# A change to a kernel

A Trainium2 kernel in Tile for eight cores. Each change is traced through the code before it is run; then its result is given, and at the end why.

## The reference

~~~python
import numpy as np
import jax
import jax.numpy as jnp
def _softmax(x, axis=-1):
    return jax.nn.softmax(x, axis=axis)
def _gelu(x):
    return jax.nn.gelu(x, approximate=True)
def _silu(x):
    return jax.nn.silu(x)
def _sigmoid(x):
    return jax.nn.sigmoid(x)
def _layernorm(x, axis=-1, eps=1e-05):
    m = jnp.mean(x, axis=axis, keepdims=True)
    v = jnp.var(x, axis=axis, keepdims=True)
    return (x - m) / jnp.sqrt(v + eps)
def _scatter_add(tgt, idx, src, axis=0):
    return tgt.at[idx].add(src)
def _segment_sum(src, seg, n):
    return jax.ops.segment_sum(src, seg, n)
kernel_name = 'mk_adaln_d1_jaxref_r8_ed8d82'
def setup_float32(seed: int=0):
    np.random.seed(seed)
    _w = jnp.asarray
    def _L0_attn_setup():
        import math
        import jax, jax.numpy as jnp
        import numpy as np
        B, T, E, H = (2, 256, 256, 16)
        D = E // H
        def _alibi_slopes(n):
            start = 2.0 ** (-2.0 ** (-(math.log2(n) - 3)))
            return np.array([start * start ** i for i in range(n)], dtype=np.float32)
        key = jax.random.key(0)
        ks = jax.random.split(key, 5)
        w_scale = 0.02
        return {'x': jax.random.normal(ks[0], (B, T, E), dtype=jnp.float32), 'Wq': jax.random.normal(ks[1], (E, E), dtype=jnp.float32) * w_scale, 'bq': jnp.zeros((E,), jnp.float32), 'Wk': jax.random.normal(ks[2], (E, E), dtype=jnp.float32) * w_scale, 'bk': jnp.zeros((E,), jnp.float32), 'Wv': jax.random.normal(ks[3], (E, E), dtype=jnp.float32) * w_scale, 'bv': jnp.zeros((E,), jnp.float32), 'Wo': jax.random.normal(ks[4], (E, E), dtype=jnp.float32) * w_scale, 'bo': jnp.zeros((E,), jnp.float32), 'slopes': jnp.asarray(_alibi_slopes(H))}
    _L0_attn_in = _L0_attn_setup()
    def _L0_ffn_setup():
        import jax, jax.numpy as jnp
        import numpy as np
        TOP_K = 4
        NUM_EXPERTS = 16
        key = jax.random.key(0)
        ks = jax.random.split(key, 6)
        B, S, H, I, E = (2, 128, 256, 224, NUM_EXPERTS)
        return {'x': jax.random.normal(ks[0], (B, S, H), dtype=jnp.float32), 'router_w': jax.random.normal(ks[1], (E, H), dtype=jnp.float32) * 0.02, 'expert_bias': jnp.zeros((E,), dtype=jnp.float32), 'gate_proj': jax.random.normal(ks[2], (E, H, I), dtype=jnp.float32) * 0.02, 'up_proj': jax.random.normal(ks[3], (E, H, I), dtype=jnp.float32) * 0.02, 'down_proj': jax.random.normal(ks[4], (E, I, H), dtype=jnp.float32) * 0.02}
    _L0_ffn_in = _L0_ffn_setup()
    _L0_c = _w((lambda *s: np.random.randn(*s).astype(np.float32) * 0.05)(1, 256))
    _L0_wmod = _w((lambda *s: np.random.randn(*s).astype(np.float32) * 0.05)(256, 6 * 256) * 256 ** (-0.5))
    _d = {'L0_attn_x': _L0_attn_in['x'], 'L0_attn_Wq': _L0_attn_in['Wq'], 'L0_attn_bq': _L0_attn_in['bq'], 'L0_attn_Wk': _L0_attn_in['Wk'], 'L0_attn_bk': _L0_attn_in['bk'], 'L0_attn_Wv': _L0_attn_in['Wv'], 'L0_attn_bv': _L0_attn_in['bv'], 'L0_attn_Wo': _L0_attn_in['Wo'], 'L0_attn_bo': _L0_attn_in['bo'], 'L0_attn_slopes': _L0_attn_in['slopes'], 'L0_ffn_router_w': _L0_ffn_in['router_w'], 'L0_ffn_expert_bias': _L0_ffn_in['expert_bias'], 'L0_ffn_gate_proj': _L0_ffn_in['gate_proj'], 'L0_ffn_up_proj': _L0_ffn_in['up_proj'], 'L0_ffn_down_proj': _L0_ffn_in['down_proj'], 'L0_c': _L0_c, 'L0_wmod': _L0_wmod}
    _x0 = _d['L0_attn_x']
    _d['L0_attn_x'] = jax.random.normal(jax.random.fold_in(jax.random.key(0), 1), (1, 1024, 256), dtype=_x0.dtype)
    del _x0
    return _d
def reference_float32(L0_attn_x, L0_attn_Wq, L0_attn_bq, L0_attn_Wk, L0_attn_bk, L0_attn_Wv, L0_attn_bv, L0_attn_Wo, L0_attn_bo, L0_attn_slopes, L0_ffn_router_w, L0_ffn_expert_bias, L0_ffn_gate_proj, L0_ffn_up_proj, L0_ffn_down_proj, L0_c, L0_wmod):
    def _L0_attn_ref(x, Wq, bq, Wk, bk, Wv, bv, Wo, bo, slopes):
        import math
        import jax, jax.numpy as jnp
        import numpy as np
        B, T, E, H = (2, 256, 256, 16)
        D = E // H
        def _alibi_slopes(n):
            start = 2.0 ** (-2.0 ** (-(math.log2(n) - 3)))
            return np.array([start * start ** i for i in range(n)], dtype=np.float32)
        b, t, e = x.shape
        h, d = (H, e // H)
        scaling = d ** (-0.5)
        q = (jnp.einsum('bte,fe->btf', x, Wq) + bq) * scaling
        k = jnp.einsum('bte,fe->btf', x, Wk) + bk
        v = jnp.einsum('bte,fe->btf', x, Wv) + bv
        q = q.reshape(b, t, h, d)
        k = k.reshape(b, t, h, d)
        v = v.reshape(b, t, h, d)
        scores = jnp.einsum('bihd,bjhd->bhij', q, k)
        pos = jnp.arange(t)
        alibi = -jnp.abs(pos[None, :] - pos[:, None]).astype(scores.dtype)
        scores = scores + slopes[:, None, None] * alibi
        probs = jax.nn.softmax(scores.astype(jnp.float32), axis=-1).astype(scores.dtype)
        out = jnp.einsum('bhij,bjhd->bihd', probs, v).reshape(b, t, e)
        return jnp.einsum('bte,fe->btf', out, Wo) + bo
    def _L0_ffn_ref(x, router_w, expert_bias, gate_proj, up_proj, down_proj):
        import jax, jax.numpy as jnp
        import numpy as np
        TOP_K = 4
        NUM_EXPERTS = 16
        logits = jnp.einsum('bsh,eh->bse', x, router_w) + expert_bias
        scores = jax.nn.softmax(logits, axis=-1)
        top_w, top_idx = jax.lax.top_k(scores, TOP_K)
        top_w = top_w / jnp.sum(top_w, axis=-1, keepdims=True)
        g = jnp.einsum('bsh,khe->bske', x, gate_proj)
        u = jnp.einsum('bsh,khe->bske', x, up_proj)
        act = jax.nn.silu(g) * u
        out = jnp.einsum('bske,keh->bskh', act, down_proj)
        sel = jnp.take_along_axis(out, top_idx[..., None], axis=2)
        return jnp.sum(sel * top_w[..., None], axis=2)
    x = L0_attn_x
    mod = (_silu(L0_c) @ L0_wmod).reshape(L0_c.shape[0], 6, 1, -1)
    sa, ca, ga, sb, cb, gb = (mod[:, 0], mod[:, 1], mod[:, 2], mod[:, 3], mod[:, 4], mod[:, 5])
    ga = (2 * (ga >= 0) - 1) * jnp.maximum(jnp.abs(ga), 0.25)
    gb = (2 * (gb >= 0) - 1) * jnp.maximum(jnp.abs(gb), 0.25)
    h = _layernorm(x, axis=-1) * (1 + ca) + sa
    x = x + ga * _L0_attn_ref(h, L0_attn_Wq, L0_attn_bq, L0_attn_Wk, L0_attn_bk, L0_attn_Wv, L0_attn_bv, L0_attn_Wo, L0_attn_bo, L0_attn_slopes)
    h = _layernorm(x, axis=-1) * (1 + cb) + sb
    x = x + gb * _L0_ffn_ref(h, L0_ffn_router_w, L0_ffn_expert_bias, L0_ffn_gate_proj, L0_ffn_up_proj, L0_ffn_down_proj)
    return x
_drawn_inputs = setup_float32
def setup_float32(seed=0):
    import zlib
    import numpy as np
    out = dict(_drawn_inputs(seed))
    spreads = {'L0_attn_bq': (0.0, 0.8),
     'L0_attn_bk': (0.0, 0.8),
     'L0_attn_bv': (0.0, 0.8),
     'L0_attn_bo': (0.0, 0.331),
     'L0_ffn_expert_bias': (0.0, 0.8)}
    factors = {'L0_attn_Wq': 8.0,
     'L0_attn_Wk': 8.0,
     'L0_attn_Wv': 8.0,
     'L0_attn_Wo': 6.051,
     'L0_attn_slopes': 8.0,
     'L0_ffn_router_w': 8.0,
     'L0_ffn_gate_proj': 8.0,
     'L0_ffn_up_proj': 8.0,
     'L0_ffn_down_proj': 8.0}
    for name, (base, spread) in spreads.items():
        noise = np.random.default_rng([zlib.crc32(name.encode()), seed]).standard_normal(out[name].shape)
        drawn = base * np.exp(spread * noise) if base else spread * noise
        out[name] = jnp.asarray(drawn.astype(out[name].dtype))
    for name, factor in factors.items():
        out[name] = (out[name] * factor).astype(out[name].dtype)
    return out
def setup_inputs():
    return {k: jnp.asarray(v).astype(jnp.bfloat16) for k, v in setup_float32(0).items()}
def reference(**inputs):
    out = reference_float32(**{k: v.astype(jnp.float32) for k, v in inputs.items()})
    return jax.tree.map(lambda v: v.astype(jnp.bfloat16), out)
~~~

## The kernel

This version passes the check below.

~~~python
import contextlib
import numpy as np
import concourse.bass as bass
from concourse import mybir
from concourse.replica_groups import get_cc_xor_peer_info
BF = mybir.dt.bfloat16
F32 = mybir.dt.float32
HF = mybir.dt.float16
ACT = mybir.ActivationFunctionType
ALU = mybir.AluOpType
SHIFT = 54.0
Z_LO, Z_HI = 1e-32, 1e34
def input_shard_spec():
    return {}
def _tables():
    p = np.arange(128)
    ident = np.eye(128, dtype=np.float32)
    above = -2.0 * np.maximum(p[None, :] - p[:, None], 0).astype(np.float32)
    d = p % 32
    gm = np.zeros((128, 128), np.float32)
    cs = np.zeros((128, 4), np.float32)
    for h in range(16):
        gm[h, (h % 4) * 32:(h % 4) * 32 + 32] = 1.0
        cs[h, h // 4] = 1.0
    sg = np.where((d >= 16) & (d <= 18), -1.0, 1.0)[:, None]
    cst = np.concatenate([ident, gm, cs, above, sg, sg], axis=1).astype(np.float16)
    mk = np.zeros((8, 128, 3, 128), np.float32)
    lo = np.arange(128, dtype=np.float32)
    for pid in range(8):
        for k in range(2):
            jb = pid ^ k
            s = 1.0 if jb <= pid else -1.0
            mk[pid, d < 16, k, :] = 1.0
            mk[pid, d == 16, k, :] = s
            mk[pid, d == 17, k, :] = s * jb * 128.0
            mk[pid, d == 18, k, :] = s * lo
            mk[pid, d == 19, k, :] = 1.0
        mk[pid, d < 16, 2, :] = 1.0
        mk[pid, d == 16, 2, :] = -4.0 * (128 * pid + lo)
        mk[pid, (d == 17) | (d == 18), 2, :] = 4.0
        mk[pid, d == 19, 2, :] = -4.0 * SHIFT
    return cst, mk.reshape(8 * 128, 384).astype(np.float16)
def kernel(tc, ins, outs):
    nc = tc.nc
    out = outs[0]
    V, S, G, T = nc.vector, nc.scalar, nc.gpsimd, nc.tensor
    x = ins["L0_attn_x"]
    cst_np, mk_np = _tables()
    cst_d = nc.inline_tensor(cst_np, name="cst_tab")
    mk_d = nc.inline_tensor(mk_np, name="mk_tab")
    es = contextlib.ExitStack()
    sb = es.enter_context(tc.sbuf_pool(name="sb", bufs=1))
    pp = es.enter_context(tc.psum_pool(name="pp", bufs=1))
    Sb = [pp.tile([128, 2, 512], F32, name=f"S{i}") for i in range(2)]
    Ob = [pp.tile([128, 512], F32, name=f"O{i}") for i in range(2)]
    Pj = [pp.tile([128, 512], F32, name=f"J{i}")[:] for i in range(2)]
    rot = {"j": 0, "s": 0, "p": 0}
    def nxt(key, lst):
        rot[key] += 1
        return lst[rot[key] % len(lst)]
    def st(shape, dt, name):
        return sb.tile(shape, dt, name=name)
    xt = [st([128, 256], BF, f"xt{k}") for k in range(2)]
    ccol = st([128, 2], BF, "ccol")
    wm = st([128, 2, 1536], BF, "wm")
    cst = st([128, 390], HF, "cst")
    mk = st([128, 384], HF, "mk")
    wqn = st([128, 2, 256], BF, "wqn")
    wkn = st([128, 2, 256], BF, "wkn")
    wvn = st([128, 2, 256], BF, "wvn")
    won = st([128, 2, 256], BF, "won")
    gk = st([16, 2, 32], BF, "gk")
    slbc = st([128, 16], BF, "slbc")
    ebbc = st([128, 16], BF, "ebbc")
    bvb = st([128, 2], BF, "bvb")
    bvc = st([128, 2], F32, "bvc")
    boc = st([128, 2], BF, "boc")
    rwn = st([16, 256], BF, "rwn")
    wgu = st([128, 4, 2, 2, 896], BF, "wgu")
    wdn = st([128, 4, 7, 256], BF, "wdn")
    junk = st([128, 512], HF, "junk")
    es.enter_context(tc.manual_schedule(engines={mybir.EngineType.PE, mybir.EngineType.Activation,
                                                 mybir.EngineType.DVE, mybir.EngineType.SP,
                                                 mybir.EngineType.Pool}))
    S.preload_act_table_set("natural_log_exp_and_others")
    V.memset(gk[:], 0.0)
    V.memset(gk[:, 0, 17:20], 1.0)
    V.memset(gk[:, 1, 16:20], 1.0)
    V.memset(junk[:], 0.0)
    WkT = st([128, 2, 16, 32], BF, "WkT")
    WqT = st([128, 2, 16, 32], BF, "WqT")
    QBD = st([128, 4, 4, 128], HF, "QBD")
    kv0 = st([128, 2, 784], HF, "kv0")
    kvr = [st([128, 784], HF, f"kv{k}") for k in range(1, 8)]
    eps = st([128, 1], F32, "eps")
    V.memset(eps[:], 1e-5)
    V.memset(WkT[:], 0.0)
    V.memset(WqT[:], 0.0)
    V.memset(kv0[:, :, 512:784].rearrange("p i (h d) -> p i h d", d=17)[:, :, :, 16:17], 1.0)
    V.memset(kvr[0][:, 512:784].rearrange("p (h d) -> p h d", d=17)[:, :, 16:17], 1.0)
    wm_d = ins["L0_wmod"][:, :].rearrange("(p k) f -> p k f", k=2)
    def wn(ap):
        return ap.rearrange("(m p) e -> p m e", p=128)
    nc.sync.dma_start(out=ccol[:], in_=ins["L0_c"][0, :].rearrange("(p k) -> p k", k=2))
    wm_d = ins["L0_wmod"][:, :].rearrange("(p k) f -> p k f", k=2)
    def wn(ap):
        return ap.rearrange("(m p) e -> p m e", p=128)
    nc.scalar.dma_start(out=cst[:], in_=cst_d[:, :])
    nc.scalar.dma_start(out=wkn[:], in_=wn(ins["L0_attn_Wk"][:, :]))
    nc.scalar.dma_start(out=wqn[:], in_=wn(ins["L0_attn_Wq"][:, :]))
    nc.scalar.dma_start(out=wvn[:], in_=wn(ins["L0_attn_Wv"][:, :]))
    nc.sync.dma_start(out=wm[:, :, 0:512], in_=wm_d[:, :, 0:512])
    pid_s = nc.sync.partition_id()
    def ldx(k):
        off = (pid_s if k == 0 else (pid_s + 9 - 2 * (pid_s % 2)) % 8) * 128
        nc.sync.dma_start(out=xt[k][:], in_=x[0, bass.ds(off, 128), :])
    ldx(0)
    nc.sync.dma_start(out=mk[:], in_=mk_d[bass.ds(pid_s * 128, 128), :])
    ldx(1)
    nc.sync.dma_start(out=wm[:, :, 512:1536], in_=wm_d[:, :, 512:1536])
    nc.sync.dma_start(out=won[:], in_=wn(ins["L0_attn_Wo"][:, :]))
    nc.sync.dma_start(out=rwn[:], in_=ins["L0_ffn_router_w"][:, :])
    with nc.allow_non_contiguous_dma("small bias vectors"):
        sl = ins["L0_attn_slopes"][:]
        G.dma_start(out=gk[:, 0, 16:17], in_=sl.rearrange("(h o) -> h o", o=1))
        G.dma_start(out=gk[:, 0, 0:16], in_=ins["L0_attn_bk"][:].rearrange("(h d) -> h d", d=16))
        G.dma_start(out=gk[:, 1, 0:16], in_=ins["L0_attn_bq"][:].rearrange("(h d) -> h d", d=16))
        G.dma_start(out=slbc[:], in_=sl.partition_broadcast(128))
    gp, up, dp = ins["L0_ffn_gate_proj"], ins["L0_ffn_up_proj"], ins["L0_ffn_down_proj"]
    dpf = dp[:, :, :].rearrange("e i h -> (e i) h").rearrange("(g p c) h -> p g c h", p=128, c=7)
    def load_gu(g, gu, k):
        nc.sync.dma_start(out=wgu[:, g, gu, k].rearrange("p (e i) -> p e i", i=224),
                          in_=(gp, up)[gu][4 * g:4 * g + 4].rearrange("e (p k) i -> k p e i", k=2)[k])
    load_gu(0, 0, 0)
    load_gu(0, 0, 1)
    ident = cst[:, 0:128]
    gmk = cst[0:16, 128:256]
    csl = cst[0:16, 256:260]
    above = cst[:, 260:388]
    sgn = cst[:, 388:389]
    mq = mk[:, 256:384]
    def warm(n, cols=512, bank=None):
        for _ in range(n):
            T.matmul((Sb[0][:, 0] if bank is None else bank)[:, 0:cols], lhsT=junk[:, 0:128], rhs=junk[:, 0:cols], start=True, stop=True)
    identb_t = st([128, 128], BF, "identb")
    mv = st([128, 2, 2], F32, "mv")
    rstd = st([128, 2], F32, "rstd")
    xh = [st([128, 256], HF, f"xh{k}") for k in range(2)]
    hT = [st([128, 2, 128], HF, f"hT{k}") for k in range(2)]
    Mq4 = st([128, 4, 128], HF, "Mq4")
    bst = [st([128, 6], F32, f"bst{i}") for i in range(2)]
    def ln_stats(k):
        V.bn_stats(out=bst[k][:], in_=xt[k][:])
        V.bn_aggr(out=mv[:, k], in_=bst[k][:])
    def ln_rstd(a, b):
        S.activation(out=rstd[:, a:b], in_=mv[:, a:b, 1], func=ACT.Ln, bias=eps[:])
        S.activation(out=rstd[:, a:b], in_=rstd[:, a:b], func=ACT.Exp, scale=-0.5)
    def ln_norm(k):
        V.tensor_scalar(out=xh[k][:], in0=xt[k][:], scalar1=mv[:, k, 0:1], scalar2=rstd[:, k:k + 1],
                        op0=ALU.subtract, op1=ALU.mult)
    ce = st([128, 2], F32, "ce")
    sc = st([128, 2], F32, "sc")
    shl = st([128, 2, 2], BF, "shl")
    mod = st([128, 12], F32, "mod")
    mhl = st([128, 12, 2], F32, "mhl")
    wmv = wm[:].rearrange("p k (s u) -> p k s u", u=256)
    def modpart(lo, hi):
        mp = nxt("j", Pj)[:, 0:24].rearrange("p (a b) -> p a b", b=2)
        for ch in range(lo, hi):
            s, h = ch // 2, ch % 2
            for k in range(2):
                if s in (3, 4):
                    lw = wmv[:, k, s].rearrange("p (q two) -> p two q", two=2)[:, h]
                else:
                    lw = wmv[:, k, s, h * 128:(h + 1) * 128]
                T.matmul(mp[:, ch, :], lhsT=lw, rhs=shl[:, k, :], start=(ch == lo and k == 0),
                         stop=(ch == hi - 1 and k == 1), skip_group_check=True)
        V.tensor_copy(out=mhl[:, lo:hi], in_=mp[:, lo:hi])
        V.tensor_tensor(out=mod[:, lo:hi], in0=mhl[:, lo:hi, 0], in1=mhl[:, lo:hi, 1], op=ALU.add)
    def wtrans(src, dt=BF, bank=None):
        ps = (nxt("j", Pj) if bank is None else bank).bitcast(dt)[:, 0:512].rearrange("p (k m f) -> p k m f", k=2, m=2)
        for kk in range(2):
            for m in range(2):
                T.transpose(ps[:, kk, m, :], src[:, m, kk * 128:(kk + 1) * 128],
                            identb_t[:] if dt == BF else ident)
        return ps
    def padview(ps):
        return ps.rearrange("p k m (h d) -> p k (m h) d", d=16)
    gl = st([16, 2, 4, 32], HF, "gl")
    acol = st([128, 2, 4], F32, "acol")
    def fr_trans(b):
        ps = nxt("j", Pj).bitcast(HF)[:, 0:256].rearrange("p (k t) -> p k t", k=2)
        for kk in range(2):
            T.transpose(ps[:, kk], xh[b][:, kk * 128:(kk + 1) * 128], ident)
        return ps
    def fr_mod(b, ps):
        for kk in range(2):
            V.tensor_scalar(out=hT[b][:, kk], in0=ps[:, kk], scalar1=mod[:, 2 + kk:3 + kk],
                            scalar2=mod[:, kk:kk + 1], op0=ALU.mult, op1=ALU.add)
    WkTf = WkT[:].rearrange("p k h d -> p k (h d)")
    WqTf = WqT[:].rearrange("p k h d -> p k (h d)")
    WvT = st([128, 2, 256], BF, "WvT")
    def KT(b):
        return (kv0[:, 0] if b == 0 else kvr[b - 1][:])[:, 0:512].rearrange("p (c t) -> p c t", c=4)
    def Va(b):
        return (kv0[:, 0] if b == 0 else kvr[b - 1][:])[:, 512:784].rearrange("p (h d) -> p h d", d=17)
    def fr_k_mm(b, half):
        ps = nxt("j", Pj)[:, 0:256].rearrange("p (a t) -> p a t", a=2)
        for c2 in range(2):
            cc = 2 * half + c2
            for kk in range(2):
                T.matmul(ps[:, c2], lhsT=WkTf[:, kk, cc * 128:(cc + 1) * 128], rhs=hT[b][:, kk],
                         start=(kk == 0), stop=(kk == 1))
        return ps
    def fr_k_ev(b, half, ps):
        for c2 in range(2):
            cc = 2 * half + c2
            V.scalar_tensor_tensor(out=KT(b)[:, cc], in0=mk[:, b * 128:(b + 1) * 128],
                                   scalar=acol[:, 0, cc:cc + 1], in1=ps[:, c2], op0=ALU.mult, op1=ALU.add)
    qps = [Ob[i][:, 0:256].rearrange("p (a t) -> p a t", a=2) for i in range(2)]
    def fr_q_mm(half):
        for cc in range(2 * half, 2 * half + 2):
            qp = qps[half][:, cc - 2 * half]
            T.matmul(qp, lhsT=ident, rhs=Mq4[:, cc], start=True, stop=False)
            for kk in range(2):
                T.matmul(qp, lhsT=WqTf[:, kk, cc * 128:(cc + 1) * 128], rhs=hT[0][:, kk],
                         start=False, stop=(kk == 1))
    def fr_q_ev(half, r, eng):
        h2_ = slice(2 * half, 2 * half + 2)
        rs = slice(32 * r, 32 * r + 32)
        if eng is V:
            V.tensor_scalar(out=QBD[rs, h2_, r], in0=qps[half][rs], scalar1=0.25, scalar2=None, op0=ALU.mult)
        else:
            S.activation(out=QBD[rs, h2_, r], in_=qps[half][rs], func=ACT.Copy, scale=0.25)
    def fr_v_mm(b, bank=None):
        ps = (nxt("j", Pj) if bank is None else bank)[:, 0:256]
        for kk in range(2):
            T.matmul(ps, lhsT=hT[b][:, kk], rhs=WvT[:, kk], start=(kk == 0), stop=(kk == 1))
        return ps.rearrange("p (h d) -> p h d", d=16)
    def fr_v_ev(b, src):
        if b == 0:
            for i in range(2):
                S.activation(out=kv0[:, i, 512:784].rearrange("p (h d) -> p h d", d=17)[:, :, 0:16], in_=src,
                             func=ACT.Copy)
        else:
            V.tensor_copy(out=Va(b)[:, :, 0:16], in_=src)
    slI = st([128, 4, 4, 128], HF, "slI")
    G.memset(QBD[:], 0.0)
    slv = slbc[:].rearrange("p (c r) -> p c r", r=4)
    for c in range(4):
        G.tensor_tensor(out=slI[:, c], in0=ident.unsqueeze(1).broadcast_to([128, 4, 128]),
                        in1=slv[:, c].unsqueeze(2).broadcast_to([128, 4, 128]), op=ALU.mult)
    with nc.allow_non_contiguous_dma("small bias vectors"):
        G.dma_start(out=bvb[:], in_=ins["L0_attn_bv"][:].rearrange("(k p) -> p k", p=128))
        G.dma_start(out=boc[:], in_=ins["L0_attn_bo"][:].rearrange("(k p) -> p k", p=128))
        G.dma_start(out=ebbc[:], in_=ins["L0_ffn_expert_bias"][:].partition_broadcast(128))
    land = st([128, 8, 256], BF, "land")
    warm(5)
    V.tensor_copy(out=identb_t[:], in_=ident)
    S.activation(out=ce[:], in_=ccol[:], func=ACT.Exp, scale=-1.0)
    psk = wtrans(wkn)
    S.activation(out=WkT[:, :, :, 0:16], in_=padview(psk), func=ACT.Copy)
    V.tensor_scalar(out=ce[:], in0=ce[:], scalar1=1.0, scalar2=None, op0=ALU.add)
    V.reciprocal(out=ce[:], in_=ce[:])
    V.tensor_tensor(out=sc[:], in0=ce[:], in1=ccol[:], op=ALU.mult)
    V.tensor_copy(out=shl[:, :, 0], in_=sc[:])
    V.tensor_tensor(out=shl[:, :, 1], in0=sc[:], in1=shl[:, :, 0], op=ALU.subtract)
    V.tensor_copy(out=gk[:, 1, 17:19], in_=gk[:, 0, 16:17].broadcast_to([16, 2]))
    for q in range(2):
        V.tensor_tensor(out=gl[:, q], in0=gk[:, q].unsqueeze(1).broadcast_to([16, 4, 32]),
                        in1=gmk.rearrange("p (r d) -> p r d", d=32), op=ALU.mult)
    warm(1)
    psq = wtrans(wqn, bank=Sb[1][:, 0])
    S.activation(out=WqT[:, :, :, 0:16], in_=padview(psq), func=ACT.Copy)
    psv = wtrans(wvn, bank=Ob[1][:])
    S.activation(out=WvT[:].rearrange("p k f -> p (k f)"), in_=psv.rearrange("p k m f -> p (k m f)"),
                 func=ACT.Copy)
    aps = nxt("j", Pj)[:, 0:8].rearrange("p (q c) -> p q c", q=2)
    for q in range(2):
        T.matmul(aps[:, q], lhsT=gl[:, q].rearrange("p r d -> p (r d)"), rhs=csl, start=(q == 0),
                 stop=(q == 1), skip_group_check=True)
    ln_stats(0)
    ln_rstd(0, 1)
    V.tensor_copy(out=acol[:], in_=aps)
    for cc in range(4):
        S.activation(out=Mq4[:, cc], in_=mq, func=ACT.Copy, scale=acol[:, 1, cc:cc + 1])
    warm(1)
    modpart(0, 4)
    V.tensor_scalar(out=mod[:, 2:4], in0=mod[:, 2:4], scalar1=1.0, scalar2=None, op0=ALU.add)
    ln_norm(0)
    warm(2)
    tp0 = fr_trans(0)
    fr_mod(0, tp0)
    ln_stats(1)
    ln_rstd(1, 2)
    ln_norm(1)
    warm(1)
    kp0 = fr_k_mm(0, 0)
    fr_q_mm(0)
    kp1 = fr_k_mm(0, 1)
    vp0 = fr_v_mm(0, Sb[1][:, 0])
    fr_q_mm(1)
    for r in range(4):
        fr_q_ev(0, r, S)
    fr_k_ev(0, 0, kp0)
    fr_k_ev(0, 1, kp1)
    V.tensor_scalar(out=kv0[:, 1, 0:512], in0=kv0[:, 0, 0:512], scalar1=sgn, scalar2=None, op0=ALU.mult)
    fr_v_ev(0, vp0)
    tp1 = fr_trans(1)
    for r in range(4):
        fr_q_ev(1, r, V)
    fr_mod(1, tp1)
    with tc.collective(replica_groups=[list(range(8))], shared_outs=[t[:] for t in kvr[1:]], sems=6) as cx:
        for arm in tc.SwitchCoreId([mybir.EngineType.Pool], n=128):
            rank = arm.logical % 8
            base = arm.logical - rank
            for k in range(2, 8):
                info = get_cc_xor_peer_info(base + rank, k, node_id_4=arm.node_id_4)
                cx.remote_dma(kvr[k - 1][:], kv0[:, 0 if rank < rank ^ k else 1], remote_sem=cx.sems[k - 2],
                              pid=info.peer_pid, routing_id=info.peer_routing_id,
                              dma_engine_mask=info.peer_dma_mask)
            for k in range(2, 8):
                back = get_cc_xor_peer_info(base + (rank ^ k), k, node_id_4=arm.node_id_4)
                cx.wait_inc(cx.sems[k - 2], bin(back.peer_dma_mask).count("1"), acquire=[kvr[k - 1][:]])
    G.memset(wgu[:, 0, 1, 0, 0:1], 0.0)
    G.memset(land[:], 0.0)
    for g in range(4):
        for gu in range(2):
            for k in range(2):
                if (g, gu) != (0, 0):
                    load_gu(g, gu, k)
        nc.sync.dma_start(out=wdn[:, g], in_=dpf[:, g])
    Pt = [st([128, 2, 4, 128], BF, f"P{i}") for i in range(4)]
    oh = [Ob[i][:, 0:136].rearrange("p (h d) -> p h d", d=17) for i in range(2)]
    def s_mm(b, hh):
        ps = nxt("s", Sb)
        for c2 in range(2):
            cc = 2 * hh + c2
            if b == 0:
                T.matmul(ps[:, c2], lhsT=above, rhs=slI[:, cc], start=True, stop=False)
            T.matmul(ps[:, c2], lhsT=KT(b)[:, cc], rhs=QBD[:, cc], start=(b != 0), stop=True)
        P = nxt("p", Pt)
        S.activation(out=P[:].rearrange("p a r q -> p a (r q)"), in_=ps[:], func=ACT.Exp)
        return P
    def pv_mm(b, hh, P, first, last):
        for c2 in range(2):
            for r in range(4):
                h = 4 * (2 * hh + c2) + r
                T.matmul(oh[hh][:, h % 8], lhsT=P[:, c2, r], rhs=Va(b)[:, h],
                         start=first and c2 == 0 and r == 0, stop=last and c2 == 1 and r == 3,
                         skip_group_check=True)
    def attention(order, work):
        slots = [(b, hh) for b in order for hh in range(2)]
        pend = []
        n = 0
        for i, (b, hh) in enumerate(slots):
            P = s_mm(b, hh)
            pend.append((b, hh, P))
            for f in work[i] if i < len(work) else []:
                f()
            if len(pend) > 1:
                pv_mm(*pend.pop(0), first=n < 2, last=n >= 14)
                n += 1
        half_norm(0)
        half_tr(0)
        pv_mm(*pend.pop(0), first=False, last=True)
        half_evac(0)
        half_wo(0)
        half_norm(1)
        half_tr(1)
        half_evac(1)
        half_wo(1)
    sg = st([128, 2, 2], F32, "sg")
    ga = st([128, 2, 2], F32, "ga")
    wos = st([128, 2, 256], HF, "wos")
    WoT = st([128, 2, 256], HF, "WoT")
    gab = st([128, 2, 2], BF, "gab")
    xres = st([128, 256], F32, "xres")
    gbb = st([128, 256], F32, "gbb")
    gbi = st([128, 256], F32, "gbi")
    gbs = st([128, 256], F32, "gbs")
    xg = st([128, 256], F32, "xg")
    xgh = st([128, 2, 256], BF, "xgh")
    rsm = st([128, 1], F32, "rsm")
    rwT = st([128, 2, 16], BF, "rwT")
    ebh = st([128, 16], F32, "ebh")
    def prep1():
        modpart(4, 12)
        V.tensor_scalar(out=mod[:, 8:10], in0=mod[:, 8:10], scalar1=1.0, scalar2=None, op0=ALU.add)
        gv = mod[:].rearrange("p (a s k) -> p a s k", a=2, s=3)[:, :, 2]
        V.tensor_scalar(out=sg[:], in0=gv, scalar1=0.0, scalar2=2.0, op0=ALU.is_ge, op1=ALU.mult)
        V.tensor_scalar(out=sg[:], in0=sg[:], scalar1=-1.0, scalar2=None, op0=ALU.add)
        V.tensor_tensor(out=ga[:], in0=gv, in1=sg[:], op=ALU.mult)
        V.scalar_tensor_tensor(out=ga[:], in0=ga[:], scalar=0.25, in1=sg[:], op0=ALU.max, op1=ALU.mult)
        for m in range(2):
            V.tensor_scalar(out=wos[:, m], in0=won[:, m], scalar1=ga[:, 0, m:m + 1], scalar2=None,
                            op0=ALU.mult)
        V.tensor_tensor(out=gab[:, 0], in0=ga[:, 0], in1=boc[:], op=ALU.mult)
        V.tensor_copy(out=gab[:, 1], in_=ga[:, 1])
        V.tensor_copy(out=bvc[:], in_=bvb[:])
        V.tensor_scalar(out=ebh[:], in0=ebbc[:], scalar1=0.5, scalar2=None, op0=ALU.mult)
    def prep2():
        ps = wtrans(wos, HF)
        V.tensor_copy(out=WoT[:].rearrange("p k f -> p (k f)"), in_=ps.rearrange("p k m f -> p (k m f)"))
    def prep3():
        bps = nxt("j", Pj).rearrange("p (q m f) -> p q m f", q=2, m=2)
        for q in range(2):
            for m in range(2):
                T.matmul(bps[:, q, m], lhsT=gab[:, q, m:m + 1].broadcast_to([128, 128]), rhs=ident,
                         start=True, stop=True)
        V.tensor_tensor(out=xres[:], in0=bps[:, 0].rearrange("p m f -> p (m f)"), in1=xt[0][:], op=ALU.add)
        V.tensor_copy(out=gbb[:], in_=bps[:, 1].rearrange("p m f -> p (m f)"))
        V.reciprocal(out=gbi[:], in_=gbb[:])
        rps = nxt("j", Pj).bitcast(BF)[:, 0:32].rearrange("p (k e) -> p k e", k=2)
        rwv = rwn[:].rearrange("e (p k) -> e k p", k=2)
        for k in range(2):
            T.transpose(rps[:, k], rwv[:, k], identb_t[0:16, 0:16])
        V.tensor_scalar(out=rwT[:], in0=rps, scalar1=0.5, scalar2=None, op0=ALU.mult)
    def nb_k(half):
        fr_k_ev(1, half, fr_k_mm(1, half))
    work = [[lambda: nb_k(0), lambda: nb_k(1)], [lambda: fr_v_ev(1, fr_v_mm(1))], [], [], [prep1], [], [prep2], [],
            [prep3]]
    rz = st([128, 16], F32, "rz")
    an = st([128, 16, 16], HF, "an")
    aT = st([128, 2, 128], HF, "aT")
    x2 = st([128, 256], F32, "x2")
    bs2 = st([128, 6], F32, "bs2")
    mv2 = st([128, 2], F32, "mv2")
    rs2 = st([128, 1], F32, "rs2")
    x2h = st([128, 2, 128], HF, "x2h")
    h2 = st([128, 2, 128], HF, "h2")
    lg = st([128, 16], F32, "lg")
    t8 = st([128, 8], F32, "t8")
    zr = st([128, 16], F32, "zr")
    th = st([128, 16], F32, "th")
    dn = st([128, 16], F32, "dn")
    ex = st([128, 16], F32, "ex")
    wt = st([128, 16], HF, "wt")
    sm = st([128, 1], F32, "sm")
    xps_l = []
    def half_norm(i):
        hs = slice(8 * i, 8 * i + 8)
        V.reciprocal(out=rz[:, hs], in_=oh[i][:, :, 16])
        V.tensor_tensor(out=an[:, hs], in0=oh[i][:, :, 0:16],
                        in1=rz[:, hs].unsqueeze(2).broadcast_to([128, 8, 16]), op=ALU.mult)
    tps = [Pj[0].bitcast(HF)[:, 0:128], Sb[1][:, 0].bitcast(HF)[:, 0:128]]
    def half_tr(i):
        hs = slice(8 * i, 8 * i + 8)
        T.transpose(tps[i], an[:, hs].rearrange("p h d -> p (h d)"), ident)
    def half_evac(i):
        V.tensor_scalar(out=aT[:, i], in0=tps[i], scalar1=bvc[:, i:i + 1], scalar2=None, op0=ALU.add)
    def half_wo(i):
        warm(1, 256)
        T.matmul(Pj[1][:, 0:256], lhsT=aT[:, i], rhs=WoT[:, i], start=(i == 0), stop=(i == 1))
    def chain():
        V.tensor_tensor(out=x2[:], in0=Pj[1][:, 0:256], in1=xres[:], op=ALU.add)
        V.bn_stats(out=bs2[:], in_=x2[:])
        V.bn_aggr(out=mv2[:], in_=bs2[:])
        S.activation(out=rs2[:], in_=mv2[:, 1:2], func=ACT.Ln, bias=eps[:])
        S.activation(out=rs2[:], in_=rs2[:], func=ACT.Exp, scale=-0.5)
        S.preload_act_table(ACT.Silu)
        x2v = x2[:].rearrange("p (q k) -> p k q", k=2)
        hps = [Pj[k].bitcast(HF)[:, 0:128] for k in range(2)]
        warm(5)
        for k in range(2):
            V.tensor_scalar(out=x2h[:, k], in0=x2v[:, k], scalar1=mv2[:, 0:1], scalar2=rs2[:], op0=ALU.subtract,
                            op1=ALU.mult)
            T.transpose(hps[k], x2h[:, k], ident)
        for k in range(2):
            V.tensor_scalar(out=h2[:, k], in0=hps[k], scalar1=mod[:, 8 + k:9 + k], scalar2=mod[:, 6 + k:7 + k],
                            op0=ALU.mult, op1=ALU.add)
    def router():
        warm(1)
        lps = Ob[1][:, 0:16]
        for k in range(2):
            T.matmul(lps, lhsT=h2[:, k], rhs=rwT[:, k], start=(k == 0), stop=(k == 1))
        V.tensor_tensor(out=lg[:], in0=lps, in1=ebh[:], op=ALU.add)
        V.max(out=t8[:], in_=lg[:])
        S.activation(out=th[:], in_=lg[:], func=ACT.Tanh, bias=t8[:, 0:1], scale=-1.0)
        V.memset(t8[:, 4:8], 3.0e38)
        V.match_replace(out=zr[:], in_to_replace=t8[:], in_values=lg[:], imm_value=-3.0e38)
        V.tensor_scalar(out=dn[:], in0=th[:], scalar1=1.0, scalar2=None, op0=ALU.add)
        V.reciprocal(out=dn[:], in_=dn[:])
        V.scalar_tensor_tensor(out=ex[:], in0=th[:], scalar=-1.0, in1=dn[:], op0=ALU.add, op1=ALU.mult)
        V.scalar_tensor_tensor(out=wt[:], in0=zr[:], scalar=-3.0e38, in1=ex[:], op0=ALU.is_equal,
                               op1=ALU.mult, accum_out=sm[:])
    act = [st([128, 4 - u % 2, 128], BF, f"act{u}") for u in range(8)]
    tmp = [st([128, 4, 128], BF, f"tmp{i}") for i in range(4)]
    silb = [st([128, 512], BF, f"sil{i}") for i in range(3)]
    wtx = st([128, 16, 32], HF, "wtx")
    wtb = st([128, 4, 128], HF, "wtb")
    fps = Ob[0][:, 0:256]
    flag_v = []
    def gu_mm(u, ps):
        for j in range(4 - u % 2):
            c = 4 * (u % 2) + j
            for gu in range(2):
                for k in range(2):
                    T.matmul(ps[gu][:, j * 128:(j + 1) * 128], lhsT=wgu[:, u // 2, gu, k, c::7], rhs=h2[:, k],
                             start=(k == 0), stop=(k == 1))
    def gu_act(u, ps):
        n = 128 * (4 - u % 2)
        S.activation(out=silb[u % 3][:, 0:n], in_=ps[0][:, 0:n], func=ACT.Silu)
        V.tensor_tensor(out=tmp[u % 4][:].rearrange("p m t -> p (m t)")[:, 0:n], in0=ps[1][:, 0:n],
                        in1=silb[u % 3][:, 0:n], op=ALU.mult)
    def wt_mm():
        wv = wtx[:].rearrange("p (g j) r -> p g (j r)", j=4)
        for g in range(4):
            T.matmul(Ob[1][:, g * 128:(g + 1) * 128], lhsT=wv[:, g], rhs=ident, start=True, stop=True)
        S.activation(out=wtb[:].rearrange("p g t -> p (g t)"), in_=Ob[1][:], func=ACT.Copy)
    def wt_mul(u):
        n = 4 - u % 2
        V.tensor_tensor(out=act[u][:], in0=tmp[u % 4][:, 0:n],
                        in1=wtb[:, u // 2].unsqueeze(1).broadcast_to([128, n, 128]), op=ALU.mult)
    def x2_scaled():
        V.reciprocal(out=rsm[:], in_=sm[:])
        V.scalar_tensor_tensor(out=xg[:], in0=x2[:], scalar=sm[:], in1=gbi[:], op0=ALU.mult, op1=ALU.mult)
        V.tensor_scalar(out=gbs[:], in0=gbb[:], scalar1=rsm[:], scalar2=None, op0=ALU.mult)
        V.tensor_copy(out=xgh[:, 0], in_=xg[:])
        V.tensor_tensor(out=xgh[:, 1], in0=xg[:], in1=xgh[:, 0], op=ALU.subtract)
    def x2_mm():
        for i in range(2):
            T.matmul(fps, lhsT=identb_t[:], rhs=xgh[:, i], start=(i == 0), stop=False)
    def down(u):
        for j in range(4 - u % 2):
            T.matmul(fps, lhsT=act[u][:, j], rhs=wdn[:, u // 2, 4 * (u % 2) + j], start=False,
                     stop=(u == 7 and j == 2))
    def ffn(first):
        sv = [[b[:, 0], b[:, 1]] for b in Sb] + [Pj]
        def gu(u):
            gu_mm(u, sv[u % 3])
            gu_act(u, sv[u % 3])
        gu_mm(0, sv[0])
        gu_mm(1, sv[1])
        gu_mm(2, sv[2])
        V.tensor_copy(out=wtx[:], in_=wt[:].unsqueeze(2).broadcast_to([128, 16, 32]))
        gu_act(0, sv[0])
        gu_act(1, sv[1])
        wt_mm()
        x2_scaled()
        gu_act(2, sv[2])
        if first:
            guard_mm()
            guard_flag()
        gu(3)
        wt_mul(0)
        wt_mul(1)
        gu(4)
        wt_mul(2)
        wt_mul(3)
        gu(5)
        x2_mm()
        down(0)
        down(1)
        wt_mul(4)
        wt_mul(5)
        gu(6)
        down(2)
        wt_mul(6)
        gu(7)
        wt_mul(7)
        if first:
            flag_v.append(nc.values_load(flag[0:1, 0:1], min_val=0, max_val=1))
        for u in range(3, 7):
            down(u)
        down(7)
    okg = st([128, 2, 16], BF, "okg")
    ones = st([128, 1], BF, "ones")
    cnt = st([1, 1], F32, "cnt")
    flag = st([1, 1], mybir.dt.int32, "flag")
    G.memset(ones[:], 1.0)
    def guard_rows():
        G.tensor_scalar(out=okg[:, 0], in0=rz[:], scalar1=1.0 / Z_HI, scalar2=None, op0=ALU.is_ge)
        G.tensor_scalar(out=okg[:, 1], in0=rz[:], scalar1=1.0 / Z_LO, scalar2=None, op0=ALU.is_le)
    def guard_mm():
        T.matmul(Ob[0][0:1, 256:288], lhsT=ones[:], rhs=okg[:].rearrange("p a h -> p (a h)"), start=True, stop=True)
    def guard_flag():
        V.tensor_reduce(out=cnt[:], in_=Ob[0][0:1, 256:288], op=ALU.add, axis=mybir.AxisListType.X)
        V.tensor_scalar(out=flag[:], in0=cnt[:], scalar1=4096.0, scalar2=None, op0=ALU.is_equal)
    rowmax = st([128, 16], F32, "rowmax")
    selA = st([128, 4, 128], HF, "selA")
    def true_max_shift():
        for h in range(16):
            cc, r = divmod(h, 4)
            ps = nxt("s", Sb)
            pv = ps[:].rearrange("p a f -> p (a f)")
            for b in range(8):
                T.matmul(pv[:, b * 128:(b + 1) * 128], lhsT=QBD[:, cc, r], rhs=KT(b)[:, cc], start=(b % 4 == 0),
                         stop=(b % 4 == 3), skip_group_check=True)
                if b == 0:
                    T.matmul(pv[:, 0:128], lhsT=slI[:, cc, r], rhs=above, start=False, stop=False,
                             skip_group_check=True)
            V.tensor_reduce(out=rowmax[:, h:h + 1], in_=pv, op=ALU.max, axis=mybir.AxisListType.X)
        V.memset(selA[:], 0.0)
        V.tensor_scalar(out=selA[:].rearrange("p c (r d) -> p c r d", d=32)[:, :, :, 19],
                        in0=rowmax[:].rearrange("p (c r) -> p c r", r=4), scalar1=-1.0, scalar2=None, op0=ALU.mult)
        for cc in range(4):
            T.matmul(Pj[0][:, cc * 128:(cc + 1) * 128], lhsT=selA[:, cc], rhs=ident, start=True, stop=True)
        dps = Pj[0].rearrange("p (c q) -> p c q", c=4)
        for r in range(4):
            rs = slice(32 * r, 32 * r + 32)
            V.tensor_tensor(out=QBD[rs, :, r], in0=QBD[rs, :, r], in1=dps[rs], op=ALU.add)
    order = list(range(8))
    attention(order, work)
    guard_rows()
    chain()
    router()
    ffn(True)
    with tc.If(flag_v[0] == 0, preferred_fallthrough_block=False):
        true_max_shift()
        attention(order, [])
        chain()
        router()
        ffn(False)
    yb = st([128, 256], BF, "yb")
    V.tensor_tensor(out=yb[:], in0=fps, in1=gbs[:], op=ALU.mult)
    with tc.collective(replica_groups=[list(range(8))], shared_outs=[land[:]], sems=1, stream="out") as cc:
        for arm in tc.SwitchCoreId([mybir.EngineType.Pool], n=128):
            rank = arm.logical % 8
            base = arm.logical - rank
            if rank == 0:
                tot = 0
                for r in range(1, 8):
                    info = get_cc_xor_peer_info(base + r, r, node_id_4=arm.node_id_4)
                    tot += bin(info.peer_dma_mask).count("1")
                cc.wait_entry_barrier(synchronizes=[land[:]])
                cc.wait_inc(cc.sems[0], tot, acquire=[land[:]])
            else:
                info = get_cc_xor_peer_info(base + rank, rank, node_id_4=arm.node_id_4)
                cc.remote_dma(land[:, rank, :], yb[:], remote_sem=cc.sems[0], pid=info.peer_pid,
                              routing_id=info.peer_routing_id, dma_engine_mask=info.peer_dma_mask)
    nc.sync.dma_start(out=out[0, 0:128, :], in_=yb[:])
    nc.scalar.dma_start(out=out[0, 128:1024, :].rearrange("(r p) f -> p r f", p=128), in_=land[:, 1:8, :])
    es.close()
~~~

## The check

Each version is built for the chip and then run in the instruction-level simulator with its race detector on. The run must end, and the outputs must be finite and agree with the reference within bounds. A version can fail by a data race, a semaphore race, a deadlock, NaN or inf, wrong values, a read of memory that it has not written, or a refusal by the build. The simulator fills memory that was never written with NaN and refuses most reads of bytes that still belong to an earlier tile. Tile gives a tile its slot at its first write; tiles of one tag take their slots in the order in which the code first writes them, while other ready work may be reordered; a deadlock over slots is found when the kernel is built. The race detector takes semaphore waits and drains, with what follows from them, as order. Queue order serves between TensorE's matmuls and transposes, except in the row-tile case below; on another engine it does not order a compute instruction's write after an earlier compute instruction's read, whatever the distance. It also counts as data races, when nothing orders them, two engines on one PSUM bank and 32-partition quadrant, reads included; two matmuls from different row tiles of one tiling mode into one bank and quadrant; and two Pool instructions in which different Q7 cores both read or both write the same 16 partitions, the cores being counted from each operand's start partition. A wait on an engine's compute instruction covers its earlier compute instructions. Most reads of SBUF or PSUM bytes last written under another tensor's name are refused, padding included.

## Change 1, to the kernel above

~~~diff
--- before.py
+++ after.py
@@ -107,8 +107,6 @@
         return ap.rearrange("(m p) e -> p m e", p=128)
     nc.scalar.dma_start(out=cst[:], in_=cst_d[:, :])
     nc.scalar.dma_start(out=wkn[:], in_=wn(ins["L0_attn_Wk"][:, :]))
-    nc.scalar.dma_start(out=wqn[:], in_=wn(ins["L0_attn_Wq"][:, :]))
-    nc.scalar.dma_start(out=wvn[:], in_=wn(ins["L0_attn_Wv"][:, :]))
     nc.sync.dma_start(out=wm[:, :, 0:512], in_=wm_d[:, :, 0:512])
     pid_s = nc.sync.partition_id()
     def ldx(k):
@@ -116,7 +114,9 @@
         nc.sync.dma_start(out=xt[k][:], in_=x[0, bass.ds(off, 128), :])
     ldx(0)
     nc.sync.dma_start(out=mk[:], in_=mk_d[bass.ds(pid_s * 128, 128), :])
+    nc.sync.dma_start(out=wqn[:], in_=wn(ins["L0_attn_Wq"][:, :]))
     ldx(1)
+    nc.sync.dma_start(out=wvn[:], in_=wn(ins["L0_attn_Wv"][:, :]))
     nc.sync.dma_start(out=wm[:, :, 512:1536], in_=wm_d[:, :, 512:1536])
     nc.sync.dma_start(out=won[:], in_=wn(ins["L0_attn_Wo"][:, :]))
     nc.sync.dma_start(out=rwn[:], in_=ins["L0_ffn_router_w"][:, :])
@@ -255,11 +255,10 @@
         G.dma_start(out=boc[:], in_=ins["L0_attn_bo"][:].rearrange("(k p) -> p k", p=128))
         G.dma_start(out=ebbc[:], in_=ins["L0_ffn_expert_bias"][:].partition_broadcast(128))
     land = st([128, 8, 256], BF, "land")
-    warm(5)
+    warm(8)
     V.tensor_copy(out=identb_t[:], in_=ident)
     S.activation(out=ce[:], in_=ccol[:], func=ACT.Exp, scale=-1.0)
     psk = wtrans(wkn)
-    S.activation(out=WkT[:, :, :, 0:16], in_=padview(psk), func=ACT.Copy)
     V.tensor_scalar(out=ce[:], in0=ce[:], scalar1=1.0, scalar2=None, op0=ALU.add)
     V.reciprocal(out=ce[:], in_=ce[:])
     V.tensor_tensor(out=sc[:], in0=ce[:], in1=ccol[:], op=ALU.mult)
@@ -269,67 +268,67 @@
     for q in range(2):
         V.tensor_tensor(out=gl[:, q], in0=gk[:, q].unsqueeze(1).broadcast_to([16, 4, 32]),
                         in1=gmk.rearrange("p (r d) -> p r d", d=32), op=ALU.mult)
-    warm(1)
-    psq = wtrans(wqn, bank=Sb[1][:, 0])
-    S.activation(out=WqT[:, :, :, 0:16], in_=padview(psq), func=ACT.Copy)
-    psv = wtrans(wvn, bank=Ob[1][:])
-    S.activation(out=WvT[:].rearrange("p k f -> p (k f)"), in_=psv.rearrange("p k m f -> p (k m f)"),
-                 func=ACT.Copy)
-    aps = nxt("j", Pj)[:, 0:8].rearrange("p (q c) -> p q c", q=2)
+    aps = Ob[1][:, 0:8].rearrange("p (q c) -> p q c", q=2)
     for q in range(2):
         T.matmul(aps[:, q], lhsT=gl[:, q].rearrange("p r d -> p (r d)"), rhs=csl, start=(q == 0),
                  stop=(q == 1), skip_group_check=True)
     ln_stats(0)
     ln_rstd(0, 1)
+    S.activation(out=WkT[:, :, :, 0:16], in_=padview(psk), func=ACT.Copy)
     V.tensor_copy(out=acol[:], in_=aps)
-    for cc in range(4):
-        S.activation(out=Mq4[:, cc], in_=mq, func=ACT.Copy, scale=acol[:, 1, cc:cc + 1])
+    modpart(0, 4)
     warm(1)
-    modpart(0, 4)
     V.tensor_scalar(out=mod[:, 2:4], in0=mod[:, 2:4], scalar1=1.0, scalar2=None, op0=ALU.add)
     ln_norm(0)
-    warm(2)
+    psq = wtrans(wqn, bank=Sb[1][:, 0])
+    S.activation(out=WqT[:, :, :, 0:16], in_=padview(psq), func=ACT.Copy)
+    for cc in range(2):
+        S.activation(out=Mq4[:, cc], in_=mq, func=ACT.Copy, scale=acol[:, 1, cc:cc + 1])
+    ln_stats(1)
+    ln_rstd(1, 2)
     tp0 = fr_trans(0)
     fr_mod(0, tp0)
-    ln_stats(1)
-    ln_rstd(1, 2)
-    ln_norm(1)
-    warm(1)
+    for cc in range(2, 4):
+        V.tensor_scalar(out=Mq4[:, cc], in0=mq, scalar1=acol[:, 1, cc:cc + 1], scalar2=None, op0=ALU.mult)
+    psv = wtrans(wvn, bank=Sb[1][:, 0])
+    V.tensor_copy(out=WvT[:].rearrange("p k f -> p (k f)"), in_=psv.rearrange("p k m f -> p (k m f)"))
     kp0 = fr_k_mm(0, 0)
     fr_q_mm(0)
+    fr_q_mm(1)
     kp1 = fr_k_mm(0, 1)
-    vp0 = fr_v_mm(0, Sb[1][:, 0])
-    fr_q_mm(1)
-    for r in range(4):
-        fr_q_ev(0, r, S)
+    vp0 = fr_v_mm(0)
+    for half in range(2):
+        for r in range(4):
+            fr_q_ev(half, r, S)
     fr_k_ev(0, 0, kp0)
+    ln_norm(1)
     fr_k_ev(0, 1, kp1)
     V.tensor_scalar(out=kv0[:, 1, 0:512], in0=kv0[:, 0, 0:512], scalar1=sgn, scalar2=None, op0=ALU.mult)
-    fr_v_ev(0, vp0)
+    V.tensor_copy(out=Va(0)[:, :, 0:16], in_=vp0)
+    G.tensor_copy(out=kv0[:, 1, 512:784], in_=kv0[:, 0, 512:784])
     tp1 = fr_trans(1)
-    for r in range(4):
-        fr_q_ev(1, r, V)
     fr_mod(1, tp1)
-    with tc.collective(replica_groups=[list(range(8))], shared_outs=[t[:] for t in kvr[1:]], sems=6) as cx:
-        for arm in tc.SwitchCoreId([mybir.EngineType.Pool], n=128):
-            rank = arm.logical % 8
-            base = arm.logical - rank
-            for k in range(2, 8):
-                info = get_cc_xor_peer_info(base + rank, k, node_id_4=arm.node_id_4)
-                cx.remote_dma(kvr[k - 1][:], kv0[:, 0 if rank < rank ^ k else 1], remote_sem=cx.sems[k - 2],
-                              pid=info.peer_pid, routing_id=info.peer_routing_id,
-                              dma_engine_mask=info.peer_dma_mask)
-            for k in range(2, 8):
-                back = get_cc_xor_peer_info(base + (rank ^ k), k, node_id_4=arm.node_id_4)
-                cx.wait_inc(cx.sems[k - 2], bin(back.peer_dma_mask).count("1"), acquire=[kvr[k - 1][:]])
-    G.memset(wgu[:, 0, 1, 0, 0:1], 0.0)
-    G.memset(land[:], 0.0)
-    for g in range(4):
-        for gu in range(2):
-            for k in range(2):
-                if (g, gu) != (0, 0):
-                    load_gu(g, gu, k)
-        nc.sync.dma_start(out=wdn[:, g], in_=dpf[:, g])
+    def exchange():
+        with tc.collective(replica_groups=[list(range(8))], shared_outs=[t[:] for t in kvr[1:]], sems=6) as cx:
+            for arm in tc.SwitchCoreId([mybir.EngineType.Pool], n=128):
+                rank = arm.logical % 8
+                base = arm.logical - rank
+                for k in range(2, 8):
+                    info = get_cc_xor_peer_info(base + rank, k, node_id_4=arm.node_id_4)
+                    cx.remote_dma(kvr[k - 1][:], kv0[:, 0 if rank < rank ^ k else 1], remote_sem=cx.sems[k - 2],
+                                  pid=info.peer_pid, routing_id=info.peer_routing_id,
+                                  dma_engine_mask=info.peer_dma_mask)
+                for k in range(2, 8):
+                    back = get_cc_xor_peer_info(base + (rank ^ k), k, node_id_4=arm.node_id_4)
+                    cx.wait_inc(cx.sems[k - 2], bin(back.peer_dma_mask).count("1"), acquire=[kvr[k - 1][:]])
+        G.memset(wgu[:, 0, 1, 0, 0:1], 0.0)
+        G.memset(land[:], 0.0)
+        for g in range(4):
+            for gu in range(2):
+                for k in range(2):
+                    if (g, gu) != (0, 0):
+                        load_gu(g, gu, k)
+            nc.sync.dma_start(out=wdn[:, g], in_=dpf[:, g])
     Pt = [st([128, 2, 4, 128], BF, f"P{i}") for i in range(4)]
     oh = [Ob[i][:, 0:136].rearrange("p (h d) -> p h d", d=17) for i in range(2)]
     def s_mm(b, hh):
@@ -358,9 +357,10 @@
             pend.append((b, hh, P))
             for f in work[i] if i < len(work) else []:
                 f()
-            if len(pend) > 1:
-                pv_mm(*pend.pop(0), first=n < 2, last=n >= 14)
+            if len(pend) > 2:
+                pv_mm(*pend.pop(0), first=n < 2, last=False)
                 n += 1
+        pv_mm(*pend.pop(0), first=False, last=True)
         half_norm(0)
         half_tr(0)
         pv_mm(*pend.pop(0), first=False, last=True)
@@ -418,7 +418,7 @@
         V.tensor_scalar(out=rwT[:], in0=rps, scalar1=0.5, scalar2=None, op0=ALU.mult)
     def nb_k(half):
         fr_k_ev(1, half, fr_k_mm(1, half))
-    work = [[lambda: nb_k(0), lambda: nb_k(1)], [lambda: fr_v_ev(1, fr_v_mm(1))], [], [], [prep1], [], [prep2], [],
+    work = [[exchange, lambda: nb_k(0), lambda: nb_k(1)], [lambda: fr_v_ev(1, fr_v_mm(1))], [], [], [prep1], [], [prep2], [],
             [prep3]]
     rz = st([128, 16], F32, "rz")
     an = st([128, 16, 16], HF, "an")
~~~

### Trace

1. The hunks in order.
   - The `wqn` and `wvn` loads move from the scalar queue to `nc.sync`, around `ldx(1)`.
   - `warm(5)` becomes `warm(8)` (bank `Sb[0][:, 0]`), and the ScalarE copy into `WkT` moves down.
   - `aps` moves from a rotating `Pj` bank to `Ob[1][:, 0:8]`. `modpart(0, 4)` moves above `warm(1)`. `psq` stays in `Sb[1][:, 0]`, and `psv` moves there from `Ob[1]`. `Mq4` is split between ScalarE and VectorE.
   - `fr_v_mm(0, Sb[1][:, 0])` becomes `fr_v_mm(0)`. `fr_q_ev` runs wholly on ScalarE. V of block 0 is evacuated by VectorE, and a Pool copy fills `kv0[:, 1, 512:784]`. `ln_norm(1)` moves.
   - The exchange, the `land` memset and the weight loads become `exchange()`, the first item of `work[0]`.
   - `attention` holds two pending slots in place of one, with one extra `pv_mm` after the loop.

2. Loads. `wqn` and `wvn` keep their shapes `[128, 2, 256]` and are written before `wtrans(wqn)` and `wtrans(wvn)` in the code. The tiles are the same, so Tile's RAW tracking supplies the waits. No fault.

3. `WkT` copy. `psk` is in a `Pj` bank. `rot["j"]` starts at 0, and `nxt` increments before it indexes, so `wtrans(wkn)` gets j=1, `Pj[1]`. Does anything take `Pj[1]` before the copy reads it? `aps` is now fixed in `Ob[1]`, and `modpart` comes after the copy with j=2, `Pj[0]`. The copy is intact. `fr_trans(0)` then takes j=3, `Pj[1]`, a write after the copy's read, which is tracked.

4. `aps` in `Ob[1]`. `V.tensor_copy(out=acol[:], in_=aps)` reads it before `fr_q_mm(1)` writes `Ob[1][:, 0:256]`. Its two groups have disjoint columns with `start=(q == 0)` only, which is the form the Trainium skill's PSUM page permits for groups sharing a bank. Closed.

5. `psq` and `psv` both in `Sb[1][:, 0]`. The ScalarE copy to `WqT` is issued before the transposes of `wvn`, and the overwrite waits on that read. `WvT` is then copied by VectorE before any later write to that bank. `psq` and `psv` hold BF data read through the same bitcast view. Closed.

6. `Mq4` chunks 2 and 3: VectorE `tensor_scalar` with an SBUF input, an fp32 `[128,1]` scalar and an HF SBUF output. The operands are legal, and both reads have writers (`mk`, `acol`).

7. Bank rotation of the projections. The counts after step 3 are:
   - `kp0 = fr_k_mm(0, 0)`: j=4, `Pj[0][:, 0:256]`.
   - `fr_q_mm(0)` and `fr_q_mm(1)`: fixed `Ob[0]` and `Ob[1]`, no increment.
   - `kp1 = fr_k_mm(0, 1)`: j=5, `Pj[1][:, 0:256]`.
   - `vp0 = fr_v_mm(0)`: `bank` is None, so j=6, `Pj[0][:, 0:256]`.

   Has `kp0` been read before j=6 is written? The only reader is `fr_k_ev(0, 0, kp0)`, which appears after `vp0` and after the eight `fr_q_ev` calls. The V matmul has `start=(kk == 0)`, so it overwrites all 256 columns. The old code gave V its own bank, `Sb[1][:, 0]`; that separation is gone. `kp0` therefore names columns that hold V of block 0 when they are read.

8. Is this a race? The V matmuls precede the read in code order. Tile orders the VectorE read behind the last write to those bytes, and the TensorE writes stay in queue order. So every access is ordered, the bytes are written under the same PSUM tile, and the build has no ground in the printed lines to refuse.

9. What `KT(0)` receives. `fr_k_ev(0, 0, ...)` stores `mk * acol + ps[:, c2]` with ps = V[token p, feature 128·c2 + t]. Chunks 0 and 1 (heads 0 to 7) hold V's values transposed in meaning. In a proper K the padding rows d = 16..31 of each 32-row group come out zero from `WkT`'s zero columns, leaving only the position terms. Now they hold V noise: Wv has spread 0.02·8 = 0.16, so over 256 normalised inputs about 0.16·16 = 2.6.

10. Size of the scores. `mk` for `mq` has row d == 16 equal to `-4.0 * (128 * pid + lo)`, and `fr_q_ev` scales by 0.25, so Q's row 16 is minus the query position. Times noise of 2.6 it gives hundreds for core 0 (position 127) and thousands for core 7 (position 1023), positive for about half the keys. The -54 of `SHIFT` does not offset that. `S.activation(... func=ACT.Exp)` then passes the fp32 and bf16 range (exponent about 88), so P holds inf. `pv_mm` makes infinite sums or inf minus inf, `rz` is 0, and `an` multiplies inf by 0: NaN.

11. Does the guard rescue it? `guard_rows` sees `rz` below 1/Z_HI, the count is not 4096, and the `tc.If` body runs. `true_max_shift` adds `-rowmax` into QBD's row d = 19, which relies on K's row 19 being exactly 1. In chunks 0 and 1 that row is now 1 + noise of 2.6, so the shift is (1 + noise)·(-rowmax). Keys with 1 + noise below zero receive a positive shift of thousands, and exp overflows again. The final normalisation gives NaN in `an`, then in `x2` and `yb`. The fault also travels: `kv0` goes to the peers, with variant 1 derived from the damaged variant 0.

12. Remaining places. The Pool copy into `kv0[:, 1, 512:784]` takes the ones column from the early memset and V from VectorE, same partitions in and out per Q7 core; the remote sends follow it. `exchange` runs in `work[0]`, before any `s_mm` on block 2, and needs nothing from later instructions, so the printed lines show no cycle.

13. Attention depth. At i=2 slot 0 pops with n=0, at i=3 slot 1 with n=1 (both first); at i=15 slot 13 pops. Slot 14 (hh=0) follows with `last=True` before `half_norm(0)`, and slot 15 before `half_norm(1)`. Four `Pt` tiles cover three pending. This closes by count.

14. Weighing. One fault is certain on every schedule: `kp0` is overwritten by `vp0` in `Pj[0]`. It is ordered, so it shows as data. The damage reaches position rows scaled by up to 1023 and breaks the fallback's shift row as well, so non-finite values are the expected form, with finite wrong values the lesser possibility.

Verdict before the run: it produces NaN or inf (chance of passing: 3 in 100).

### Result

The version produced NaN or inf.

~~~text
concourse.bass_interp.WorkerFailure: Worker process crashed during simulation: 1 (exit code 1), 2 (exit code 1), 3 (exit code 1), 4 (exit code 1), 5 (exit code 1), 6 (exit code 1), 7 (exit code 1), 8 (exit code 1)
Worker 1 raised bass_rust.NonfiniteError: dt.float32@S1_101_set:[[1024, 128], [1, 1024]]_acted has 18927 nonfinite elements, 14.440155029296875%
(The other workers' errors are in this exception's `raised`, and on stderr.)
~~~

## Trying a fix

Steps 7 to 10 found this fault. Worker 1's error names the exponentials of `S1`, viewed as 1024 columns, with 18927 nonfinite elements (14.44%), as step 10's overflow predicts. A repair must keep `kp0` intact until `fr_k_ev(0, 0, kp0)`; the old bank `Sb[1][:, 0]` supplies that.

~~~diff
--- before.py
+++ after.py
@@ -297,5 +297,5 @@
     fr_q_mm(1)
     kp1 = fr_k_mm(0, 1)
-    vp0 = fr_v_mm(0)
+    vp0 = fr_v_mm(0, Sb[1][:, 0])
     for half in range(2):
         for r in range(4):
~~~

`kp0` keeps `Pj[0]`, `kp1` keeps `Pj[1]`, and `tp1` takes `Pj[0]` only after `kp0` is evacuated. `Sb[1][:, 0]` is free once VectorE has copied `psv` into `WvT`, which the V matmul itself reads; the first `s_mm` then waits for the copy of `vp0`. The rotation stays consistent in `attention`. The remaining risk is a hidden fault in the moved exchange or the Pool copy, though both have tracked operands. Chance of passing: 88 in 100.

The patched version passed the check.

The run confirms that giving `vp0` the bank `Sb[1][:, 0]` lets the whole version pass; it was not run on a chip. The patch cures the fault. It gives up one part of the change, V's place in the `Pj` rotation, and the first `s_mm`, which takes `Sb[1]`, waits for the evacuation of `vp0`. By the printed lines, moving `fr_k_ev(0, 0, kp0)` above `vp0 = fr_v_mm(0)` would also keep `kp0` and leave V in the rotation; that was not run. No other hunk was tested alone.

## Why change 1 failed

The deciding rule is in the code: `nxt("j", Pj)` hands out two banks in turn, so a third request reuses the first, and any result still in that bank must already have been read in code order. Before the change, the explicit bank argument of `fr_v_mm` kept V out of the rotation, so `kp0` and `kp1` could both stay live until their copies.

On a chip the harm is the same: TensorE writes land in issue order, by the Trainium skill's PSUM page, so K would be V there too.

The trace in hindsight. The forecast was right. Step 7 decided it, by counting the rotation to j=6 and seeing that `kp0` is read after `vp0` is written. Steps 9 and 10 carried the loss to an overflow in the exponential. The tile of the message is the bank that hh=0 always takes, as damage to chunks 0 and 1 requires; that it was block 0's slot is likely.

The run bears out step 8: no race and no refusal came first. It stopped in the exponential, so the infinite sums of step 10 and the guard and fallback path of step 11 were not seen. The patched version differs in the `vp0` line alone, so what steps 2 to 6, 12 and 13 found sound passes the check with it: the loads, the reuse of `Ob[1]` and `Sb[1]`, the Pool copy, the moved exchange and the deeper pending list.

To carry over. When a change moves a result from a fixed PSUM bank into a two-bank rotation, count the rotation from its start and check that each earlier result is read, in code order, before its bank comes round again. Ordered tracking then gives no race, only the wrong data.
